# A change to a kernel

A Trainium2 kernel in Tile. Each change is traced through the code before it is run; then its result is given, and at the end why.

## The inputs

From the reference program:

~~~python
kernel_name = 'mk_gnn_ffn_d1_gnn_r8_7d8d88'
~~~

The reference program's inputs, by name, type and shape:

~~~text
x: float32 [1250, 512]
src: int32 [40000]
dst: int32 [40000]
L0_gnn_W1: float32 [512, 16]
L0_gnn_b1: float32 [16]
L0_gnn_W2: float32 [16, 512]
L0_gnn_b2: float32 [512]
L0_ffn_Wr: float32 [512, 8]
L0_ffn_br: float32 [8]
L0_ffn_W1: float32 [8, 512, 256]
L0_ffn_b1: float32 [8, 256]
L0_ffn_W2: float32 [8, 256, 512]
L0_ffn_b2: float32 [8, 512]
~~~

## The kernel

This version passes the check below.

~~~python
from contextlib import ExitStack
import concourse.bass as bass
import concourse.tile as tile
from concourse import mybir
from concourse.masks import make_identity
from concourse._compat import with_exitstack
F32 = mybir.dt.float32
F32R = mybir.dt.float32r
BF16 = mybir.dt.bfloat16
F16 = mybir.dt.float16
I32 = mybir.dt.int32
AF = mybir.ActivationFunctionType
ALU = mybir.AluOpType
AX = mybir.AxisListType
PSUM = bass.MemoryType.PSUM
DRAM = bass.MemoryType.DRAM
P = 125
NT = 10
N = P * NT
NCH = 320
BLOCKS = [(0, 128, 8, 0), (128, 128, 12, 8)]
SPANS = [(0, 64, 6, 8), (64, 128, 8, 6), (128, 192, 10, 4), (192, 256, 12, 4), (256, 320, 4, 8)]
JOBS = [[(0, 0), (0, 2), (0, 4)], [(1, 0), (1, 2), (1, 4)], [(1, 6), (1, 8)], [(0, 6)], [(1, 10)]]
NREL = 20
G = 16
PADL = 6
BW = 636
D = 512
KD = D // 128
F = 16
NE = 8
H = 256
EPS = 1e-5
LNC = [(0, 500), (500, 1000), (1000, 1250)]
C_R, C_W, C_M = F, F + NE, F + NE + F + 1
NA = C_M + 1
NS = 17
NS0 = 14
KZ = 65
NX = NA - C_R
DX = D + 2
NW = D + NX
@with_exitstack
def gnn_ffn_kernel(
    ctx: ExitStack,
    tc: tile.TileContext,
    x: bass.AP,
    xT: bass.AP,
    src: bass.AP,
    dst: bass.AP,
    g_w1: bass.AP,
    g_b1: bass.AP,
    g_w2: bass.AP,
    g_b2: bass.AP,
    f_wr: bass.AP,
    f_br: bass.AP,
    f_w1: bass.AP,
    f_b: bass.AP,
    f_w2: bass.AP,
    out: bass.AP,
):
    nc = tc.nc
    V = nc.vector
    A = nc.scalar
    MM = nc.tensor.matmul
    ctx.enter_context(tc.manual_schedule())
    ctx.enter_context(nc.allow_low_precision(reason="whole numbers, exact in their types"))
    const = ctx.enter_context(tc.tile_pool(name="const", bufs=1))
    dram = ctx.enter_context(tc.tile_pool(name="dram", bufs=1, space=DRAM))
    res = ctx.enter_context(tc.tile_pool(name="res", bufs=1))
    ps = ctx.enter_context(tc.tile_pool(name="ps", bufs=1, space=PSUM))
    rp = ctx.enter_context(tc.tile_pool(name="rp", bufs=1))
    build = ExitStack()
    Cp = build.enter_context(tc.tile_pool(name="Cp", bufs=1, side="right"))
    wk = build.enter_context(tc.tile_pool(name="wk", bufs=1, side="right"))
    edges = ExitStack()
    ed = edges.enter_context(tc.tile_pool(name="ed", bufs=1, side="right"))
    first = ExitStack()
    xp = first.enter_context(tc.tile_pool(name="xp", bufs=1))
    wtile = const.tile([128, 512], BF16, name="wtile")
    V.memset(wtile, 0.0)
    act0 = const.tile([128, 1], F32, name="act0")
    V.memset(act0, 1.0)
    A.activation(act0, act0, AF.Sqrt)
    def keep_warm(dest, n):
        for _ in range(n):
            MM(dest, wtile[:, :128], wtile[:, :dest.shape[1]], start=True, stop=True)
    pwarm = ps.tile([128, 512], F32, name="pwarm", tag="A", bufs=3)
    keep_warm(pwarm, 6)
    EDGES = {"src": src, "dst": dst}
    def load_edges(i, name, b):
        m = (64 + 128 * b) % NCH
        nc.sync.dma_start(i[:, b], EDGES[name][m * P:(m + 128) * P].rearrange("(q p) -> q p", p=P))
    idx = {name: ed.tile([128, 3, P], I32, name=f"idx_{name}") for name in EDGES}
    for name in EDGES:
        load_edges(idx[name], name, 0)
    wa = const.tile([128, KD, NA], F32, name="wa")
    w17 = xp.tile([F + 1, D], F32, name="w17", tag="junk")
    nc.sync.dma_start(w17[:F], g_w2)
    nc.sync.dma_start(w17[F:], g_b2[None, :])
    nc.sync.dma_start(wa[:, :, :F], g_w1.rearrange("(k p) f -> p k f", p=128))
    nc.sync.dma_start(wa[:, :, C_R:C_W], f_wr.rearrange("(k p) e -> p k e", p=128))
    xs = xp.tile([P, NT, D], F32, name="xs")
    xTs = xp.tile([128, KD, N], F32, name="xTs")
    for name, T0, T1 in (("x", 0, 2), ("x", 2, 3), ("T", 0, 1), ("x", 3, 5), ("T", 1, 2), ("T", 2, 3)):
        if name == "x":
            for p0, p1 in ((0, 112), (112, P)):
                nc.sync.dma_start(
                    xs[p0:p1, 2 * T0:2 * T1, :].rearrange("p (T j) d -> p T (j d)", j=2),
                    x.rearrange("(T p j) d -> p T (j d)", j=2, p=P)[p0:p1, T0:T1])
            if T0 == 0:
                for b in (1, 2):
                    for e in EDGES:
                        load_edges(idx[e], e, b)
        else:
            n0, n1 = LNC[T0]
            nc.sync.dma_start(xTs[:, :, n0:n1], xT[:, :, n0:n1])
    w1 = res.tile([128, NE, KD, H], F32R, name="w1")
    for e in range(NE):
        nc.sync.dma_start(w1[:, e].bitcast(F32), f_w1[e].rearrange("(k p) h -> p k h", p=128))
    dd = dram.tile([N, DX], F32, name="dd")
    nc.sync.dma_start(dd[:, :D], x)
    ident = const.tile([128, 128], F32, name="ident")
    make_identity(nc, ident)
    iota_row = const.tile([128, 128], F32, name="iota_row")
    nc.gpsimd.iota(iota_row, pattern=[[1, 128]], base=0, channel_multiplier=0,
                   allow_small_or_imprecise_dtypes=True)
    identb = const.tile([128, 128], BF16, name="identb")
    A.copy(identb, ident)
    iota16 = ed.tile([128, 128, G], BF16, name="iota16")
    A.copy(iota16[:, :64], iota_row[:, :64, None].to_broadcast([128, 64, G]))
    nc.gpsimd.iota(iota16[:, 64:], pattern=[[1, 64], [0, G]], base=64, channel_multiplier=0,
                   allow_small_or_imprecise_dtypes=True)
    olo = [ed.tile([P, 128, G], BF16, name=f"olo{i}") for i in range(2)]
    ocb = [ed.tile([P, 120, G], BF16, name=f"ocb{i}") for i in range(2)]
    for i in range(2):
        nc.gpsimd.memset(olo[i][:, P:, :], 0.0)
    ones512 = ed.tile([128, 128], F32, name="ones512")
    nc.gpsimd.memset(ones512, 1.0 / D)
    nc.gpsimd.memset(wa[:, :, C_M:], 1.0 / D)
    one = const.tile([128, 1], F32, name="one")
    nc.gpsimd.memset(one, 1.0)
    eps = const.tile([128, 1], F32, name="eps")
    nc.gpsimd.memset(eps, EPS)
    onesb = const.tile([128, 128], BF16, name="onesb")
    nc.gpsimd.memset(onesb, 1.0)
    iota_x = ed.tile([128, BW], F16, name="iota_x")
    nc.gpsimd.iota(iota_x, pattern=[[1, BW]], base=-PADL, channel_multiplier=0,
                   allow_small_or_imprecise_dtypes=True)
    iota_p = const.tile([128, 1], F32, name="iota_p")
    nc.gpsimd.iota(iota_p, pattern=[[0, 1]], base=0, channel_multiplier=1,
                   allow_small_or_imprecise_dtypes=True)
    ta = const.tile([P, NT], F32, name="ta")
    nc.gpsimd.iota(ta.rearrange("p (T j) -> p T j", j=2), pattern=[[250, 5], [1, 2]], base=1,
                   channel_multiplier=2, allow_small_or_imprecise_dtypes=True)
    iota_s = const.tile([P, NS, NT], F32, name="iota_s")
    nc.gpsimd.iota(iota_s, pattern=[[1, NS], [0, NT]], base=0, channel_multiplier=0,
                   allow_small_or_imprecise_dtypes=True)
    iota_r = rp.tile([P, 128, NT], BF16, name="iota_r")
    nc.gpsimd.iota(iota_r, pattern=[[1, 128], [0, NT]], base=0, channel_multiplier=0,
                   allow_small_or_imprecise_dtypes=True)
    gb1 = const.tile([P, F], F32, name="gb1")
    br = const.tile([P, NE], F32, name="br")
    wraw = rp.tile([KZ, NW], F32, name="wraw")
    nc.gpsimd.memset(wraw[:, :D], 0.0)
    def late_loads():
        nc.sync.dma_start(gb1, g_b1[None, :].to_broadcast([P, F]))
        nc.sync.dma_start(br, f_br[None, :].to_broadcast([P, NE]))
        for i in range(3):
            nc.sync.dma_start(wraw[16 * i:16 * i + 16, :D], g_w2)
        for i in (48, 64):
            nc.sync.dma_start(wraw[i:i + 1, :D], g_b2[None, :])
    reset = rp.tile([P, NE, NT], BF16, name="reset")
    reset_e = rp.tile([P, NT, NE], BF16, name="reset_e")
    tri = rp.tile([P, 128], BF16, name="tri")
    ones9 = rp.tile([128, NE + 1], F32, name="ones9")
    nti = rp.tile([128, NE + 1], I32, name="nti")
    wst = rp.tile([KZ, NW], F32R, name="wst")
    wT = rp.tile([128, KD, KZ], F32, name="wT")
    z = rp.tile([P, NT, KZ], F32, name="z")
    def small_constants():
        V.tensor_scalar(tri, iota_row[:P], iota_p[:P], -1.0, op0=ALU.is_le, op1=ALU.mult)
        V.memset(reset, 1.0)
        V.memset(reset_e, 1.0)
        V.memset(ones9, 1.0)
        V.memset(nti, 0)
        V.memset(reset[:, :, 0:1], 0.0)
        V.memset(reset_e[:, :, 0:1], 0.0)
        V.memset(z[:, :, 48:KZ], 0.0)
        V.memset(z[:, :, 48:KZ:16], 1.0)
        V.memset(a2[:, :, F:], 1.0)
    def weights_turn():
        pwT = ps.tile([128, KD, KZ], F32, name="pwT", tag="A", bufs=3)
        for k in range(KD):
            nc.tensor.transpose(pwT[:, k, :], wraw[:, k * 128:(k + 1) * 128], ident[:KZ, :KZ])
        A.copy(wT, pwT)
    def weights_router():
        pwr = ps.tile([KZ, NX], F32, name="pwr", tag="A", bufs=3)
        for k in range(KD):
            MM(pwr, wT[:, k, :], wa[:, k, C_R:], start=(k == 0), stop=(k == KD - 1))
        A.copy(wraw[:, D:], pwr)
        A.copy(wst, wraw)
    def weights_low():
        V.tensor_sub(wst[32:49], wraw[32:49], wst[32:49].bitcast(F32))
    def split_index(t, i, b):
        V.tensor_scalar(t["q"][:, b], i[:, b], -124.5, 1.0 / 250, op0=ALU.add, op1=ALU.mult)
        V.tensor_scalar(t["half"][:, b], i[:, b], 1, None, op0=ALU.arith_shift_right)
        V.tensor_scalar(t["par"][:, b], i[:, b], 1, None, op0=ALU.bitwise_and)
        V.scalar_tensor_tensor(t["lo"][:, b], t["q"][:, b], -float(P), t["half"][:, b],
                               op0=ALU.mult, op1=ALU.add)
        V.scalar_tensor_tensor(t["hi"][:, b], t["q"][:, b], 2.0, t["par"][:, b], op0=ALU.mult,
                               op1=ALU.add)
    def index_tiles(pool, name):
        return {n: pool.tile([128, 3, P], dt, name=f"{n}_{name}")
                for n, dt in (("q", I32), ("half", I32), ("par", I32), ("lo", BF16), ("hi", BF16))}
    def by_edge(v, e, name, b0, b1):
        m0, m1 = 128 * b0, min(128 * b1, NCH)
        p_ = ps.tile([P, m1 - m0], v.dtype, name=f"pe_{name}{b0}", tag="m", bufs=3)
        for b in range(b0, b1):
            n = min(128, NCH - 128 * b)
            nc.tensor.transpose(p_[:, 128 * b - m0:128 * b - m0 + n], v[:n, b, :],
                                identb[:n, :n])
        A.copy(e[:, m0:m1], p_)
    def bc(v, n=F):
        return v[:, :, None].to_broadcast([P, NT, n])
    phc = res.tile([P, NT, NA], F32, name="phc")
    ss = res.tile([P, NT], F32, name="ss")
    a2 = res.tile([P, NT, F + 1], F32, name="a2")
    x1 = res.tile([P, 2, NT], F32, name="x1")
    r1 = res.tile([P, 2, NT], F32, name="r1")
    sc = res.tile([P, NT], F32, name="sc")
    dinv = r1[:, 0]
    dinv2 = res.tile([P, NT], F32, name="dinv2")
    NR = BLOCKS[-1][2] + BLOCKS[-1][3]
    C = Cp.tile([128, NR, 10, 128], BF16, name="C")
    B = [Cp.tile([128, 2, BW], BF16, name=f"B{b}") for b in range(2)]
    cnt = [Cp.tile([128, W // 2, 2], BF16, name=f"cnt{b}") for b, (_, _, W, _) in enumerate(BLOCKS)]
    flag = ed.tile([1, 1], I32, name="flag")
    found = ed.tile([128, 1], F32, name="found")
    by_src = index_tiles(ed, "f")
    dm2 = ed.tile([128, 3], I32, name="dm2")
    nd20 = ed.tile([128, 3], F32, name="nd20")
    rel10 = ed.tile([128, 3, P], BF16, name="rel10")
    cb = ed.tile([128, 3, P], BF16, name="cb")
    e_lo, e_cb, e_rel = [ed.tile([P, NCH], BF16, name=n) for n in ("e_lo", "e_cb", "e_rel")]
    def edges_split(b0, b1):
        V.tensor_scalar(dm2[:, b0:b1], idx["dst"][:, b0:b1, 0], 1, None, op0=ALU.arith_shift_right)
        split_index(by_src, idx["src"], slice(b0, b1))
        V.tensor_scalar(nd20[:, b0:b1], dm2[:, b0:b1], -20.0, None, op0=ALU.mult)
    def edges_window(b0, b1):
        for b in range(b0, b1):
            A.activation(rel10[:, b], idx["dst"][:, b], AF.Identity, scale=10.0,
                         bias=nd20[:, b:b + 1])
    def edges_lo(b0, b1):
        by_edge(by_src["lo"], e_lo, "lo", b0, b1)
    def edges_cb(b0, b1):
        V.tensor_add(cb[:, b0:b1], rel10[:, b0:b1], by_src["hi"][:, b0:b1])
    edges_split(0, 1)
    edges_window(0, 1)
    edges_lo(0, 1)
    edges_cb(0, 1)
    pw = ps.tile([128, KD, F + 1], F32, name="pw", tag="m", bufs=3)
    for k in range(KD):
        nc.tensor.transpose(pw[:, k, :], w17[:, k * 128:(k + 1) * 128], ident[:F + 1, :F + 1])
    A.copy(wa[:, :, C_W:C_M], pw)
    keep_warm(pwarm, 1)
    by_edge(cb, e_cb, "cb", 0, 1)
    keep_warm(pwarm, 3)
    pc = ps.tile([128, C_M], F32, name="pc", tag="m", bufs=3)
    for k in range(KD):
        MM(pc, ones512, wa[:, k, :C_M], start=(k == 0), stop=(k == KD - 1))
    def onehot_lo(i):
        g = G * i
        V.tensor_tensor(olo[i % 2][:, :P, :], e_lo[:, None, g:g + G].to_broadcast([P, P, G]),
                        iota16[:P, :P, :], op=ALU.is_equal)
    late_loads()
    groups = [(m, W, nb) for m0, m1, W, nb in SPANS for m in range(m0, m1, G)]
    chains = []
    def step(n):
        for _ in range(n):
            while chains:
                c = chains.pop(0)
                try:
                    next(c)
                except StopIteration:
                    continue
                chains.append(c)
                break
    def onehots(i, n):
        g, W, nb = groups[i]
        onehot_lo(i)
        step(n)
        V.tensor_tensor(ocb[i % 2][:, :10 * W, :],
                        e_cb[:, None, g:g + G].to_broadcast([P, 10 * W, G]),
                        iota16[:P, :10 * W, :], op=ALU.is_equal)
        step(n)
    def between(i):
        if i == FIRST:
            loops(0)
            psq = ps.tile([NT, P], F32, name="psq", tag="ph")
            nc.tensor.transpose(psq, x1[:, 0], ident[:P, :P])
            A.copy(sqT, psq)
        if i == FIRST + 1:
            add_b1()
        for _ in range(BETWEEN.get(i, 0)):
            next(pairs)
    def counts(i, warm=0):
        g, W, nb = groups[i]
        for s in range(0, G, nb):
            n = min(nb, G - s)
            if s == G - nb:
                between(i)
            pb = ps.tile([128, n, 10 * W], F32, name=f"pb{g}_{s}", tag="A", bufs=3)
            if s == 0:
                keep_warm(pb.rearrange("p c n -> p (c n)"), warm)
            for c in range(n):
                MM(pb[:, c, :], olo[i % 2][:, :, s + c], ocb[i % 2][:, :10 * W, s + c],
                   start=True, stop=True)
            m = g + s
            if m < 256:
                m0, _, _, r0 = BLOCKS[m // 128]
                A.copy(C[:, r0:r0 + W, :, m - m0:m - m0 + n].rearrange("p r h c -> p (r h) c"),
                       pb.rearrange("p c n -> p n c"))
            else:
                for b, (_, _, Wb, r0) in enumerate(BLOCKS):
                    A.copy(C[:, r0 + Wb - 2:r0 + Wb, :, m - 256:m - 256 + n].rearrange(
                        "p r h c -> p (r h) c"),
                        pb[:, :, 20 * b:20 * b + 20].rearrange("p c n -> p n c"))
    xw = ed.tile([NA, N], F32, name="xw")
    phs = {}
    nx0 = ed.tile([P, NT], F32, name="nx0")
    for t in range(0, NT, 2):
        nc.gpsimd.tensor_scalar(nx0[:, t:t + 2], xs[:, t:t + 2, 0], -1.0, None, op0=ALU.mult)
    def ln_w1(i):
        c, k = divmod(i, KD)
        n0, n1 = LNC[c]
        if k == 0:
            phs[c] = ps.tile([NA, 512], F32, name=f"ph{c}", tag=("ph", "pa")[c % 2])
        MM(phs[c][:, :n1 - n0], wa[:, k, :], xTs[:, k, n0:n1], start=(k == 0), stop=(k == KD - 1))
        if k == KD - 1:
            A.copy(xw[:, n0:n1], phs[c][:, :n1 - n0])
    def ln_turn():
        pt = ps.tile([P, NT, NA], F32, name="pt", tag="pa")
        for t in range(NT):
            nc.tensor.transpose(pt[:, t, :], xw[:, t * P:t * P + P], ident[:NA, :NA])
        A.copy(phc, pt)
    junk = xp.tile([P, D], F32, name="junk", tag="junk")
    def ln_square(t):
        A.activation(junk, xs[:, t, :], AF.Square, bias=nx0[:, t:t + 1], accum_out=ss[:, t:t + 1])
    dmB = ed.tile([128, 2, 2], F32, name="dmB")
    def count_rel(b, pcnt):
        m0, n, W, r0 = BLOCKS[b]
        ohr = ed.tile([P, W, 128], BF16, name=f"ohr{b}", tag=("t0f", "ohr")[b])
        for w0, w1_, c0, c1, m, v0 in ((0, W - 2, 0, 128, m0, 0), (W - 2, W, 64, 128, m0, W - 2),
                                      (W - 2, W, 0, 64, 256 - 0, 2 * b)):
            nw, nc_ = w1_ - w0, c1 - c0
            V.tensor_tensor(
                ohr[:, w0:w1_, c0:c1].rearrange("p w (g i) -> p w g i", i=G),
                e_rel[:, m + c0:m + c1].rearrange("p (g i) -> p g i", i=G)[:, None].to_broadcast(
                    [P, nw, nc_ // G, G]),
                iota16[:P, 10 * v0:10 * (v0 + nw):10, None, :].to_broadcast([P, nw, nc_ // G, G]),
                op=ALU.is_equal)
        for r in range(W):
            MM(pcnt[:, r0 + r:r0 + r + 1], ohr[:, r, :], onesb[:P, :1], start=True, stop=True)
        A.copy(cnt[b].rearrange("p r j -> p (r j)"), pcnt[:, r0:r0 + W])
        for i in range(2):
            V.tensor_scalar(B[b][:, i], iota_x, dmB[:, b, i:i + 1], None, op0=ALU.is_equal)
    def place(b, r, t):
        o = PADL + P * t - r // 2
        return B[b][:, int(r == BLOCKS[b][2] - 2), o:o + 128]
    def degree(pdeg, t):
        ops = [(b, r) for job in JOBS for b, r in job]
        for i, (b, r) in enumerate(ops):
            MM(pdeg[:, t, :], place(b, r, t), cnt[b][:, r // 2, :], start=(i == 0),
               stop=(i == len(ops) - 1))
    h3 = [p.tile([P, NT, 3, F], BF16, name=f"h3_{i}") for i, p in enumerate((ed, wk))]
    hf = wk.tile([P, NT, F], F32, name="hf")
    rest = wk.tile([P, NT, F], F32, name="rest")
    b1t = ed.tile([NT, NT, F], F32, name="b1t")
    nc.gpsimd.affine_select(
        out=b1t, in_=gb1[:NT, None, :].to_broadcast([NT, NT, F]), compare_op=ALU.is_equal,
        fill=0.0, base=0, pattern=[[-1, NT], [0, F]], channel_multiplier=1)
    sqT = ed.tile([NT, P], F32, name="sqT")
    pa = {}
    sums = {}
    def first_parts():
        yield V.tensor_add(dm, phc[:, :, C_M], nx0)
        yield V.tensor_mul(dm, dm, dm)
        yield V.scalar_tensor_tensor(ss, dm, -float(D), ss, op0=ALU.mult, op1=ALU.add)
        yield A.activation(x1[:, 1], ss, AF.Sqrt, scale=1.0 / D, bias=eps[:P])
        yield
        yield V.reciprocal(r1, x1)
        yield V.tensor_mul(sc, r1[:, 0], r1[:, 1])
        V.tensor_mul(h3[0][:, :, 0, :], phc[:, :, :F], bc(sc))
        yield V.tensor_mul(hf, phc[:, :, :F], bc(sc))
        yield V.tensor_sub(rest, hf, h3[0][:, :, 0, :])
        yield V.tensor_copy(h3[0][:, :, 1, :], rest)
        yield V.tensor_sub(h3[0][:, :, 2, :], rest, h3[0][:, :, 1, :])
        V.tensor_mul(dinv2, dinv, dinv)
    def window_sums(layer, q, cuts=(0, NT)):
        for _ in window_pairs(layer, (q,), cuts):
            pass
    def window_pairs(layer, jobs, cuts=(0, NT)):
        for q in jobs:
            py = sums[q] = ps.tile([128, 6, 3, F], F32, name=f"py{layer}_{q}", tag="m", bufs=3)
            for h0, h1 in zip(cuts, cuts[1:]):
                for i, (b, r) in enumerate(JOBS[q]):
                    for j in range(2):
                        for h in range(h0, h1):
                            MM(py[:, 2 * i + j].rearrange("p c f -> p (c f)"),
                               C[:P, BLOCKS[b][3] + r + j, h, :],
                               h3[layer][:, h].rearrange("p c f -> p (c f)"),
                               start=(h == 0 and i == 0 and j == 0), stop=(h == NT - 1),
                               skip_group_check=True)
                    yield
    def window_parts(layer, q, py):
        nr = 2 * len(JOBS[q])
        y = wk.tile([128, 6, F], F32, name=f"y{layer}_{q}", tag="y", bufs=5)
        y3 = wk.tile([128, 6, 3, F], BF16, name=f"y3{layer}_{q}", tag="y3", bufs=5)
        yield V.tensor_reduce(y[:, :nr], py[:, :nr].rearrange("p r c f -> p r f c"), axis=AX.X,
                              op=ALU.add)
        yield V.tensor_copy(y3[:, :nr, 0, :], y[:, :nr])
        yield V.tensor_sub(y[:, :nr], y[:, :nr], y3[:, :nr, 0, :])
        yield V.tensor_copy(y3[:, :nr, 1, :], y[:, :nr])
        yield V.tensor_sub(y3[:, :nr, 2, :], y[:, :nr], y3[:, :nr, 1, :])
        ready.append((layer, q, y3))
    ready = []
    def put_together():
        for layer, q, y3 in ready:
            for i, (b, r) in enumerate(JOBS[q]):
                for t in range(5):
                    MM(pa[layer][:, t].rearrange("p j c f -> p (j c f)"), place(b, r, t),
                       y3[:, 2 * i:2 * i + 2].rearrange("p j c f -> p (j c f)"), start=False,
                       stop=(q == len(JOBS) - 1 and i == len(JOBS[q]) - 1), skip_group_check=True)
        ready.clear()
    def loops(layer):
        pa[layer] = ps.tile([128, 5, 2, 3, F], F32, name=f"pa{layer}", tag="pa")
        MM(pa[layer].rearrange("p t j c f -> p (t j c f)"), identb[:P],
           h3[layer].rearrange("p t c f -> p (t c f)"), start=True, stop=False,
           skip_group_check=True)
    def add_b1():
        MM(pa[0][:P].rearrange("p t j c f -> p (t j) c f")[:, :, 0, :], sqT, b1t, start=False,
           stop=False, skip_group_check=True)
    HALVES = (slice(0, 6), slice(6, NT))
    def halves(*ops):
        for op in ops:
            for h in HALVES:
                op(h)
    def layer_sums(layer):
        def op(h):
            V.tensor_reduce(hf[:, h], pa[layer][:P].rearrange("p t j c f -> p (t j) f c")[:, h],
                            axis=AX.X, op=ALU.add)
        return op
    dm = ed.tile([P, NT], F32, name="dm")
    LN = {3: (0, 1), 4: (2, 3), 5: (4,), 6: (5,), 7: (6,), 8: (7,), 9: (8,), 10: (9, 10), 11: (11,)}
    FIRST = 15
    BETWEEN = {15: 1}
    PAIRS = {16: 2, 17: 2, 18: 2, 19: 1}
    SQUARES = {0: (1,), 1: (2,), 2: (3,), 3: (4, 5, 6), 4: (7,), 5: (8,), 6: (9,)}
    WARM = (2, 2, 4, 6, 0, 0, 0, 0, 0, 0, 0, 0, 3, 3, 3, 3, 1, 0, 0, 0)
    pairs = window_pairs(0, (0, 1, 2))
    keep_warm(pwarm, 4)
    ln_square(0)
    for i in range(len(groups)):
        onehots(i, 1 if i < 12 else 2)
        if i == 1:
            edges_split(1, 3)
            V.tensor_sub(wa[:, :, :C_M], wa[:, :, :C_M],
                         pc[:, None, :].to_broadcast([128, KD, C_M]))
        if i == 12:
            ln_turn()
        if i == 1:
            edges_window(1, 3)
        counts(i, WARM[i])
        for t in SQUARES.get(i, ()):
            ln_square(t)
        for k in LN.get(i, ()):
            ln_w1(k)
        if i == 2:
            edges_lo(1, 3)
            edges_cb(1, 3)
            by_edge(rel10, e_rel, "rel", 0, 3)
            by_edge(cb, e_cb, "cb", 1, 3)
            V.tensor_copy(dmB, dm2[:, :2, None].to_broadcast([128, 2, 2]))
            for b in range(2):
                V.tensor_scalar(dmB[:64, b, 1:], dm2[:64, 2:], float(b - BLOCKS[b][2] // 2 + 1),
                                None, op0=ALU.add)
            pcnt = ps.tile([128, NREL], F32, name="pcnt", tag="m", bufs=3)
        if i in (3, 4):
            count_rel(i - 3, pcnt)
        if i == 7:
            V.tensor_reduce(found, pcnt, axis=AX.X, op=ALU.add)
            pv = ps.tile([1, 1], F32, name="pv", tag="m", bufs=3)
            MM(pv, found, one, start=True, stop=True)
        if i == 9:
            V.tensor_scalar(flag, pv, -1.0, float(NCH * P), op0=ALU.mult, op1=ALU.add)
        if i == 6:
            pdeg = ps.tile([128, 5, 2], F32, name="pdeg", tag="m", bufs=3)
            for t in range(5):
                degree(pdeg, t)
            A.activation(x1[:, 0], pdeg[:P].rearrange("p t j -> p (t j)"), AF.Sqrt, bias=one[:P])
        if i == 13:
            general = nc.values_load(flag[0:1, 0:1], min_val=0, max_val=NCH * P)
        if i == 12:
            chains.append(first_parts())
            first.close()
            wp = ctx.enter_context(tc.tile_pool(name="wp", bufs=1, reuse_waits="tile"))
            w2 = wp.tile([128, NE, 2, D], F32R, name="w2")
            for e in range(NE):
                nc.sync.dma_start(w2[:, e].bitcast(F32),
                                  f_w2[e].rearrange("(m p) o -> p m o", p=128))
        for _ in range(PAIRS.get(i, 0)):
            next(pairs)
    chains += [window_parts(0, q, sums[q]) for q in range(2)]
    step(99)
    for q in (3, 4):
        window_sums(0, q)
    edges.close()
    hp = ctx.enter_context(tc.tile_pool(name="hp", bufs=1, reuse_waits="tile"))
    w1h = hp.tile([128, NE, KD, H], F32R, name="w1h")
    w2h = hp.tile([128, NE, 2, D], F32R, name="w2h")
    W = ((w1, w1h), (w2, w2h))
    def less_high(layer, *es):
        w, wh = W[layer - 1]
        for e in es:
            A.activation(wh[:, e], w[:, e].bitcast(F32), AF.Copy, scale=-1.0)
    def low(layer, *es):
        w, wh = W[layer - 1]
        for e in es:
            nc.gpsimd.dma_start(w[:, e].bitcast(F32), wh[:, e].bitcast(F32), accum_op=ALU.add)
    def low_here(layer, *es):
        w, wh = W[layer - 1]
        for e in es:
            V.tensor_add(w[:, e], w[:, e].bitcast(F32), wh[:, e].bitcast(F32))
    def split(layer, *es):
        for e in es:
            less_high(layer, e)
            low(layer, e)
    split(1, 0, 1)
    put_together()
    split(1, 2, 3)
    chains += [window_parts(0, q, sums[q]) for q in range(2, len(JOBS))]
    step(99)
    put_together()
    weights_turn()
    less_high(2, 4)
    weights_router()
    split(1, 4, 5, 6, 7)
    split(2, 0, 1, 2)
    less_high(2, 3)
    small_constants()
    pwarm = ps.tile([128, 512], F32, name="pwarm1", tag="A", bufs=3)
    keep_warm(pwarm, 6)
    def scaled(dest):
        return lambda h: V.scalar_tensor_tensor(
            dest[:, h], hf[:, h], 0.0,
            dinv2[:, h, None].to_broadcast([P, h.stop - h.start, F]), op0=ALU.max, op1=ALU.mult)
    halves(layer_sums(0), scaled(rest), scaled(h3[1][:, :, 0, :]),
           lambda h: V.tensor_sub(rest[:, h], rest[:, h], h3[1][:, h, 0, :]),
           lambda h: V.tensor_copy(h3[1][:, h, 1, :], rest[:, h]),
           lambda h: V.tensor_sub(h3[1][:, h, 2, :], rest[:, h], h3[1][:, h, 1, :]))
    window_sums(1, 0, (0, 6, NT))
    loops(1)
    for q in range(1, len(JOBS)):
        window_sums(1, q)
    for q in range(len(JOBS)):
        chains.append(window_parts(1, q, sums[q]))
        if q == 0:
            low_here(2, 4)
            weights_low()
        step(2 if q > 1 else 4)
    step(99)
    put_together()
    halves(layer_sums(1), lambda h: V.tensor_mul(
        a2[:, h, :F], hf[:, h], dinv[:, h, None].to_broadcast([P, h.stop - h.start, F])))
    pwarm = ps.tile([128, 512], F32, name="pwarm2", tag="A", bufs=3)
    keep_warm(pwarm, 4)
    def general_path():
        with ExitStack() as gs:
            ga = gs.enter_context(tc.tile_pool(name="ga", bufs=1))
            gw = gs.enter_context(tc.tile_pool(name="gw", bufs=2))
            eg = {}
            for name in ("src", "dst"):
                i = ga.tile([128, 3, P], I32, name=f"gidx_{name}")
                for b in range(3):
                    load_edges(i, name, b)
                t = index_tiles(ga, f"g{name}")
                split_index(t, i, slice(0, 3))
                eg[name] = []
                for v in ("lo", "hi"):
                    e = ga.tile([P, NCH], F32, name=f"ge_{v}{name}")
                    by_edge(t[v], e, f"g{v}{name}", 0, 3)
                    eg[name].append(e)
            def onehots(name, m, dt):
                lo, hi = eg[name]
                o = gw.tile([P, P], dt, name=f"o{name}{m}", tag=f"o{name}{dt}")
                V.tensor_scalar(o, iota_row[:P, :P], lo[:, m:m + 1], None, op0=ALU.is_equal)
                oh = gw.tile([P, NT], dt, name=f"oh{name}{m}", tag=f"oh{name}{dt}")
                V.tensor_scalar(oh, iota_row[:P, :NT], hi[:, m:m + 1], None, op0=ALU.is_equal)
                return o, oh
            pdeg = ps.tile([P, NT], F32, name="gpdeg", tag="ph")
            for m in range(NCH):
                o, oh = onehots("dst", m, BF16)
                MM(pdeg, o, oh, start=(m == 0), stop=(m == NCH - 1))
            gd = ga.tile([P, NT], F32, name="gd")
            V.tensor_scalar(gd, pdeg, 1.0, None, op0=ALU.add)
            A.activation(gd, gd, AF.Sqrt)
            V.reciprocal(gd, gd)
            V.tensor_mul(sc, gd, r1[:, 1])
            hs = ga.tile([P, NT, F], F32, name="ghs")
            V.tensor_mul(hs, phc[:, :, :F], bc(sc))
            h3 = ga.tile([P, NT, 3, F], BF16, name="gh3")
            rest = ga.tile([P, NT, F], F32, name="grest")
            for layer in range(2):
                V.tensor_copy(h3[:, :, 0, :], hs)
                V.tensor_sub(rest, hs, h3[:, :, 0, :])
                V.tensor_copy(h3[:, :, 1, :], rest)
                V.tensor_sub(h3[:, :, 2, :], rest, h3[:, :, 1, :])
                acc = ps.tile([P, NT, F], F32, name=f"gacc{layer}", tag="pa")
                for m in range(NCH):
                    o, oh = onehots("src", m, BF16)
                    pT = ps.tile([P, P], BF16, name=f"pT{layer}_{m}", tag="m", bufs=3)
                    nc.tensor.transpose(pT, o, identb[:P, :P])
                    oT = gw.tile([P, P], BF16, name=f"oT{layer}_{m}", tag="oT")
                    A.copy(oT, pT)
                    pg = ps.tile([P, NT, 3 * F], F32, name=f"pg{layer}_{m}", tag="A", bufs=3)
                    MM(pg.rearrange("p t f -> p (t f)"), oT, h3.rearrange("p t c f -> p (t c f)"),
                       start=True, stop=True)
                    pick = gw.tile([P, NT, 3 * F], F32, name=f"pick{layer}_{m}", tag="pick", bufs=1)
                    V.tensor_mul(pick, pg, bc(oh, 3 * F))
                    msg = gw.tile([P, F], F32, name=f"msg{layer}_{m}", tag="msg")
                    V.tensor_reduce(msg, pick.rearrange("p t (c f) -> p f c t", c=3), axis=AX.XY,
                                    op=ALU.add)
                    od, odh = onehots("dst", m, F32)
                    put = gw.tile([P, NT, F], F32, name=f"put{layer}_{m}", tag="put")
                    V.tensor_mul(put, bc(odh), msg[:, None, :].to_broadcast([P, NT, F]))
                    MM(acc.rearrange("p t f -> p (t f)"), od, put.rearrange("p t f -> p (t f)"),
                       start=(m == 0), stop=(m == NCH - 1))
                V.tensor_add(hs, acc, hs)
                V.tensor_mul(hs, hs, bc(gd))
                if layer == 0:
                    V.tensor_add(hs, hs, gb1[:, None, :].to_broadcast([P, NT, F]))
                    V.scalar_tensor_tensor(hs, hs, 0.0, bc(gd), op0=ALU.max, op1=ALU.mult)
            V.tensor_copy(a2[:, :, :F], hs)
    build.close()
    with tc.If(general > 0):
        general_path()
    fa = ctx.enter_context(tc.tile_pool(name="fa", bufs=1, reuse_waits="tile"))
    route = ExitStack()
    rt = route.enter_context(tc.tile_pool(name="rt", bufs=1, side="right", reuse_waits="tile"))
    MASK = -4096
    pwarm = ps.tile([128, 512], F32, name="pwarm3", tag="A", bufs=3)
    keep_warm(pwarm, 2)
    halves(
        lambda h: V.tensor_scalar(
            z[:, h, :64].rearrange("p t (i f) -> p t i f", f=32)[:, :, :, :F].bitcast(I32),
            a2[:, h, None, :F].to_broadcast([P, h.stop - h.start, 2, F]).bitcast(I32), MASK, None,
            op0=ALU.bitwise_and),
        lambda h: V.tensor_sub(z[:, h, F:32], a2[:, h, :F], z[:, h, :F]))
    zT = rt.tile([KZ, NT, P], F32R, name="zT")
    pax = ps.tile([P, NT, NX], F32, name="pax", tag="pa")
    def turn_z(t0, t1, copy):
        pz = ps.tile([KZ, 4, P], F32, name=f"pzT{t0}", tag="m", bufs=3)
        for t in range(t0, t1):
            nc.tensor.transpose(pz[:, t - t0, :], z[:, t, :], ident[:P, :P])
        copy(zT[:, t0:t1, :], pz[:, :t1 - t0, :])
    xd = rt.tile([P, NT, D], F32, name="xd")
    def add_d(t, engine):
        po = ps.tile([P, D], F32, name=f"pz{t}", tag="A", bufs=3)
        MM(po, zT[:, t, :], wst[:, :D], start=True, stop=True)
        (A.copy if engine is A else V.tensor_copy)(xd[:, t, :], po)
        if t % 2:
            nc.gpsimd.dma_start(
                dd[125 * (t - 1):125 * (t + 1), :D].rearrange("(p j) d -> p j d", j=2),
                xd[:, t - 1:t + 1, :], accum_op=ALU.add)
    turn_z(0, 2, A.copy)
    turn_z(2, 6, V.tensor_copy)
    add_d(0, A)
    add_d(1, V)
    turn_z(6, 10, A.copy)
    add_d(2, A)
    add_d(3, A)
    for t in range(NT):
        MM(pax[:, t, :], zT[:, t, :], wst[:, D:], start=True, stop=True)
    st = rt.tile([P, NT, 2], F32, name="st")
    qf = rt.tile([P, NT, F + 2], F32, name="qf")
    V.tensor_copy(qf[:, :, F + 1], ss)
    V.scalar_tensor_tensor(qf[:, :, :F + 1], phc[:, :, C_W:C_M], 2.0, pax[:, :, NE:NE + F + 1],
                           op0=ALU.mult, op1=ALU.add)
    lg = rt.tile([P, NT, NE], F32, name="lg")
    V.tensor_add(lg, pax[:, :, :NE], phc[:, :, C_R:C_W])
    V.tensor_mul(qf[:, :, :F + 1], qf[:, :, :F + 1], a2)
    V.tensor_add(st[:, :, 0], pax[:, :, NX - 1], phc[:, :, C_M])
    sd = rt.tile([P, NT], F32, name="sd")
    V.tensor_reduce(sd, qf, axis=AX.X, op=ALU.add)
    A.activation(sd, sd, AF.Sqrt, scale=1.0 / D, bias=eps[:P])
    add_d(4, A)
    V.reciprocal(st[:, :, 1], sd)
    for j in range(2):
        nc.sync.dma_start(dd[:, D:].rearrange("(T p j) d -> j p T d", p=P, j=2)[j],
                          st.rearrange("p (T j) d -> j p T d", j=2)[j])
    for t in range(5, NT):
        add_d(t, A)
    less_high(2, 5, 6, 7)
    low(2, 3)
    bs = rt.tile([P, NT, NE], F32, name="bs")
    V.tensor_mul(bs, br[:, None, :].to_broadcast([P, NT, NE]), bc(sd, NE))
    V.tensor_add(lg, lg, bs)
    best = rt.tile([P, NT], F32, name="best")
    V.tensor_reduce(best, lg, axis=AX.X, op=ALU.max)
    key = rt.tile([P, NT, NE], F32, name="key")
    V.tensor_tensor(key, lg, bc(best, NE), op=ALU.is_equal)
    seen = rt.tile([P, NT, NE], F32, name="seen")
    V.tensor_tensor_scan(seen.rearrange("p t e -> p (t e)"),
                         reset_e.rearrange("p t e -> p (t e)"),
                         key.rearrange("p t e -> p (t e)"), 0.0, op0=ALU.mult, op1=ALU.add)
    mask = rt.tile([P, NE, NT], BF16, name="mask")
    V.scalar_tensor_tensor(mask.rearrange("p e t -> p t e"), seen, 1.0, key, op0=ALU.is_equal,
                           op1=ALU.mult)
    run = rt.tile([P, NE, NT], BF16, name="run")
    V.tensor_tensor_scan(run.rearrange("p e t -> p (e t)"), reset.rearrange("p e t -> p (e t)"),
                         mask.rearrange("p e t -> p (e t)"), 0.0, op0=ALU.mult, op1=ALU.add)
    prk = ps.tile([128, NE, NT], F32, name="prk", tag="m", bufs=3)
    MM(prk.rearrange("p e t -> p (e t)"), onesb[:P], run.rearrange("p e t -> p (e t)"),
       start=True, stop=False)
    MM(prk.rearrange("p e t -> p (e t)"), tri, mask.rearrange("p e t -> p (e t)"),
       start=False, stop=True)
    pn = ps.tile([128, NE], F32, name="pn", tag="m", bufs=3)
    MM(pn, onesb[:P], run[:, :, NT - 1], start=True, stop=True)
    mine = rt.tile([P, NE, NT], F32, name="mine")
    V.tensor_mul(mine, prk[:P], mask)
    rk = rt.tile([P, NT], F32, name="rk")
    V.tensor_reduce(rk, mine.rearrange("p e t -> p t e"), axis=AX.X, op=ALU.add)
    V.tensor_scalar(nti[:, 1:], pn, 63.5, 1.0 / 128, op0=ALU.add, op1=ALU.mult)
    rki = rt.tile([P, NT], I32, name="rki")
    V.tensor_scalar(rki, rk, -63.5, 1.0 / 128, op0=ALU.add, op1=ALU.mult)
    base = rt.tile([128, NE + 1], F32, name="base")
    V.tensor_tensor_scan(base, ones9, nti, 0.0, op0=ALU.mult, op1=ALU.add)
    slb = rt.tile([P, NT], BF16, name="slb")
    V.scalar_tensor_tensor(slb, rki, -128.0, rk, op0=ALU.mult, op1=ALU.add)
    V.tensor_mul(mine, base[:P, :NE, None].to_broadcast([P, NE, NT]), mask)
    ohr = rt.tile([P, 128, NT], F16, name="ohr")
    V.tensor_tensor(ohr, slb[:, None, :].to_broadcast([P, 128, NT]), iota_r, op=ALU.is_equal)
    sl = rt.tile([P, NT], F32, name="sl")
    V.tensor_reduce(sl, mine.rearrange("p e t -> p t e"), axis=AX.X, op=ALU.add)
    ge = rt.tile([128, NS, NE], F32, name="ge")
    V.tensor_tensor(ge, iota_row[:, :NS, None].to_broadcast([128, NS, NE]),
                    base[:, None, 1:].to_broadcast([128, NS, NE]), op=ALU.is_ge)
    V.tensor_add(sl, sl, rki)
    ej = rt.tile([128, NS], F32, name="ej")
    V.tensor_reduce(ej, ge, axis=AX.X, op=ALU.add)
    oht = rt.tile([P, NS, NT], F32, name="oht")
    V.tensor_tensor(oht, sl[:, None, :].to_broadcast([P, NS, NT]), iota_s, op=ALU.is_equal)
    V.tensor_scalar(ej, ej, float(NE - 1), None, op0=ALU.min)
    tv = rt.tile([P, NS, NT], F16, name="tv")
    V.tensor_mul(tv, oht, ta[:, None, :].to_broadcast([P, NS, NT]))
    ptk = ps.tile([128, NS], F32, name="ptk", tag="m", bufs=3)
    for t in range(NT):
        MM(ptk, ohr[:, :, t], tv[:, :, t], start=(t == 0), stop=(t == NT - 1))
    pwarm = ps.tile([128, 512], F32, name="pwarm4", tag="A", bufs=3)
    keep_warm(pwarm, 16)
    gix = fa.tile([128, NS], I32, name="gix")
    V.tensor_scalar(gix, ptk, -1.0, 0.0, op0=ALU.add, op1=ALU.max)
    eji = fa.tile([1, NS + 3], I32, name="eji")
    V.tensor_copy(eji[:, :NS], ej[0:1])
    V.tensor_copy(eji[:, NS:NS + 1], base[0:1, NE:])
    emp = rt.tile([128, NS], F32, name="emp")
    V.tensor_scalar(emp, ptk, 0.0, 8192.0, op0=ALU.is_equal, op1=ALU.mult)
    six = fa.tile([128, NS], I32, name="six")
    V.scalar_tensor_tensor(six, ptk, -1.0, emp, op0=ALU.add, op1=ALU.add)
    route.close()
    fp = ctx.enter_context(tc.tile_pool(name="fp", bufs=2, side="right", reuse_waits="tile"))
    ejs = fa.tile([1, NS], I32, name="ejs")
    scatters = []
    S = {}
    def gather(j):
        S["xg", j] = fa.tile([128, DX], F32, name=f"xg{j}", tag="xg", bufs=6)
        nc.gpsimd.indirect_dma_start(
            out=S["xg", j], out_offset=None, in_=dd,
            in_offset=bass.IndirectOffsetOnAxis(ap=gix[:, j:j + 1], axis=0))
    def biases(j):
        e = nc.sync.value_load((eji if j == 0 else ejs)[0:1, j:j + 1], min_val=0, max_val=NE - 1)
        S["b", j] = fa.tile([128, H + D], F32, name=f"b{j}", tag="b", bufs=4)
        nc.sync.dma_start(S["b", j], f_b[bass.ds(e, 1)].to_broadcast([128, H + D]))
    def norm(j, parts=1):
        xg = S["xg", j]
        S["xn", j] = fp.tile([128, D], F32, name=f"xn{j}", tag="xn", bufs=3)
        for i in range(parts):
            c = slice(i * D // parts, (i + 1) * D // parts)
            V.tensor_scalar(S["xn", j][:, c], xg[:, c], xg[:, D:D + 1], xg[:, D + 1:],
                            op0=ALU.subtract, op1=ALU.mult)
        if j == 0:
            V.tensor_copy(ejs, eji[:, :NS])
    def add_b2(j):
        xg = S["xg", j][:, :D]
        V.tensor_add(xg, xg, S["b", j][:, H:])
    def load_e(j):
        S["e", j] = nc.values_load(eji[0:1, j:j + 1], engines=(mybir.EngineType.PE,), min_val=0,
                                   max_val=NE - 1, skip_runtime_bounds_check_because=(
                                       "it is the least of a count and NE - 1"))
    def turn_x(j, parts=1):
        S["xT", j] = xT_ = fp.tile([128, 3, KD, 128], F32R, name=f"xT{j}", tag="xT")
        n = KD // parts
        for i in range(parts):
            pt = ps.tile([128, n, 128], F32, name=f"pt{j}_{i}", tag="A", bufs=3)
            for k in range(n):
                c = (i * n + k) * 128
                nc.tensor.transpose(pt[:, k, :], S["xn", j][:, c:c + 128], ident)
            r = slice(i * n, (i + 1) * n)
            A.copy(xT_[:, 0, r], pt)
            V.tensor_sub(xT_[:, 2, r], pt, xT_[:, 0, r].bitcast(F32))
    def turn_sign(j):
        A.activation(S["xT", j][:, 1], S["xT", j][:, 0].bitcast(F32), AF.Copy, scale=-1.0)
    def layer1(j, between=None):
        p1 = ps.tile([128, H], F32, name=f"p1{j}", tag="m", bufs=3)
        for i, w in enumerate((w1h, w1, w1h)):
            for k in range(KD):
                MM(p1, S["xT", j][:, i, k, :], w[:, bass.ds(S["e", j], 1), k, :],
                   start=(i == 0 and k == 0), stop=(i == 2 and k == KD - 1))
            if i == 0 and between:
                between()
        S["h", j] = fp.tile([128, H], F32, name=f"h{j}", tag="h")
        V.tensor_sub(S["h", j], p1, S["b", j][:, :H])
    def turn_h(j):
        p_ = ps.tile([128, 2, 128], F32, name=f"ph{j}", tag="m", bufs=3)
        for m in range(2):
            nc.tensor.transpose(p_[:, m, :], S["h", j][:, m * 128:(m + 1) * 128], ident)
        S["hT", j] = hT = fp.tile([128, 3, 2, 128], F32R, name=f"hT{j}", tag="hT")
        A.activation(hT[:, 0], p_, AF.Relu, scale=-1.0)
        V.scalar_tensor_tensor(hT[:, 2], p_, 0.0, hT[:, 0].bitcast(F32), op0=ALU.min, op1=ALU.add)
        A.activation(hT[:, 1], hT[:, 0].bitcast(F32), AF.Copy, scale=-1.0)
    def layer2(j, after=None, between=None, columns=D):
        hT = S["hT", j]
        ot = fp.tile([128, D], F32, name=f"ot{j}", tag="ot", bufs=3)
        for c in range(0, D, columns):
            cs = slice(c, c + columns)
            p2 = ps.tile([128, columns], F32, name=f"p2{j}_{c}", tag="A", bufs=3)
            for i, w in enumerate((w2, w2h, w2h)):
                for m in range(2):
                    MM(p2, hT[:, i, m, :], w[:, bass.ds(S["e", j], 1), m, cs],
                       start=(i == 0 and m == 0), stop=(i == 2 and m == 1))
                if i == 0 and c == 0 and after:
                    after()
                if i == 1 and between:
                    between()
            V.tensor_add(ot[:, cs], S["xg", j][:, cs], p2)
        s_ = nc.gpsimd.indirect_dma_start(
            out=out, out_offset=bass.IndirectOffsetOnAxis(ap=six[:, j:j + 1], axis=0),
            in_=ot, in_offset=None, bounds_check=N - 1, oob_is_err=False)
        for o in scatters:
            tc.declare_no_dep(s_.ins, o.ins, reason="rows of other tokens")
        scatters.append(s_)
    def ffn(j0, j1):
        def on(f, j, **k):
            if j0 <= j < j1:
                f(j, **k)
        for j in range(j0 - 5, j1):
            on(gather, j + 5)
            if j + 3 == 0:
                low_here(2, 5, 6, 7)
            if j0 < j < j1 - 1:
                turn_h(j)
            on(norm, j + 3, parts=1 + (j + 3 == 0))
            on(biases, j + 3)
            if j < j0:
                on(load_e, j + 3)
            if j + 1 > j0:
                on(turn_x, j + 2)
                on(turn_sign, j + 2)
                on(layer1, j + 1, between=(lambda: turn_h(j)) if j == j0 else None)
            elif j + 1 == j0:
                layer1(j0, between=lambda: turn_x(j0 + 1))
                turn_sign(j0 + 1)
            elif j + 2 == j0:
                turn_x(j0, parts=2)
                turn_sign(j0)
            on(add_b2, j + 1)
            after = (lambda: load_e(j + 3)) if j + 3 < j1 else None
            if j == j1 - 2:
                layer2(j, between=lambda: turn_h(j + 1))
            elif j == j1 - 1:
                layer2(j, columns=D // 2)
            else:
                on(layer2, j, after=after)
    ffn(0, NS0)
    more = nc.values_load(eji[0:1, NS:NS + 1], min_val=0, max_val=NS)
    with tc.If(more > NS0):
        ffn(NS0, NS)
_INS = [
    "x", "xT", "src", "dst", "L0_gnn_W1", "L0_gnn_b1", "L0_gnn_W2", "L0_gnn_b2", "L0_ffn_Wr",
    "L0_ffn_br", "L0_ffn_W1", "L0_ffn_b", "L0_ffn_W2",
]
def kernel(**inputs):
    import numpy as np
    import concourse.bacc as bacc
    from concourse.bass_utils import run_bass_kernel_spmd
    nc = bacc.Bacc("TRN2", target_bir_lowering=False, num_devices=1)
    x = np.asarray(inputs["x"]).reshape(5, P, 2, KD, 128)
    inputs = dict(inputs, xT=x.transpose(4, 3, 0, 2, 1).reshape(128, KD, NT * P),
                  L0_ffn_b=np.concatenate([np.asarray(inputs["L0_ffn_b1"]),
                                           np.asarray(inputs["L0_ffn_b2"])], axis=1))
    arrays, args = {}, []
    for name in _INS:
        a = np.ascontiguousarray(inputs[name])
        arrays[f"in_{name}"] = a
        args.append(nc.dram_tensor(f"in_{name}", a.shape, mybir.dt.from_np(a.dtype),
                                   kind="ExternalInput").ap())
    out = nc.dram_tensor("out", (N, D), F32, kind="ExternalOutput").ap()
    with tile.TileContext(nc) as tc:
        gnn_ffn_kernel(tc, *args, out)
    r = run_bass_kernel_spmd(nc, [arrays], core_ids=[0])
    return r.results[0]["out"]
~~~

## The check

Each version is built for the chip and then run in the instruction-level simulator with its race detector on. The run must end, and the outputs must be finite and agree with the reference within bounds. A version can fail by a data race, a semaphore race, a deadlock, NaN or inf, wrong values, a read of memory that it has not written, or a refusal by the build. The simulator fills memory that was never written with NaN and refuses most reads of bytes that still belong to an earlier tile. Tile gives a tile its slot at its first write; tiles of one tag take their slots in the order in which the code first writes them, while other ready work may be reordered; a deadlock over slots is found when the kernel is built.

## Change 1, to the kernel above

~~~diff
--- before.py
+++ after.py
@@ -86,7 +86,7 @@
         for _ in range(n):
             MM(dest, wtile[:, :128], wtile[:, :dest.shape[1]], start=True, stop=True)
     pwarm = ps.tile([128, 512], F32, name="pwarm", tag="A", bufs=3)
-    keep_warm(pwarm, 6)
+    keep_warm(pwarm, 7)
     EDGES = {"src": src, "dst": dst}
     def load_edges(i, name, b):
         m = (64 + 128 * b) % NCH
@@ -94,8 +94,11 @@
     idx = {name: ed.tile([128, 3, P], I32, name=f"idx_{name}") for name in EDGES}
     for name in EDGES:
         load_edges(idx[name], name, 0)
+    for b in (1, 2):
+        for name in EDGES:
+            load_edges(idx[name], name, b)
     wa = const.tile([128, KD, NA], F32, name="wa")
-    w17 = xp.tile([F + 1, D], F32, name="w17", tag="junk")
+    w17 = xp.tile([F + 1, D], F32, name="w17")
     nc.sync.dma_start(w17[:F], g_w2)
     nc.sync.dma_start(w17[F:], g_b2[None, :])
     nc.sync.dma_start(wa[:, :, :F], g_w1.rearrange("(k p) f -> p k f", p=128))
@@ -108,10 +111,6 @@
                 nc.sync.dma_start(
                     xs[p0:p1, 2 * T0:2 * T1, :].rearrange("p (T j) d -> p T (j d)", j=2),
                     x.rearrange("(T p j) d -> p T (j d)", j=2, p=P)[p0:p1, T0:T1])
-            if T0 == 0:
-                for b in (1, 2):
-                    for e in EDGES:
-                        load_edges(idx[e], e, b)
         else:
             n0, n1 = LNC[T0]
             nc.sync.dma_start(xTs[:, :, n0:n1], xT[:, :, n0:n1])
@@ -259,16 +258,20 @@
     edges_window(0, 1)
     edges_lo(0, 1)
     edges_cb(0, 1)
-    pw = ps.tile([128, KD, F + 1], F32, name="pw", tag="m", bufs=3)
-    for k in range(KD):
-        nc.tensor.transpose(pw[:, k, :], w17[:, k * 128:(k + 1) * 128], ident[:F + 1, :F + 1])
-    A.copy(wa[:, :, C_W:C_M], pw)
-    keep_warm(pwarm, 1)
+    keep_warm(pwarm, 2)
     by_edge(cb, e_cb, "cb", 0, 1)
-    keep_warm(pwarm, 3)
-    pc = ps.tile([128, C_M], F32, name="pc", tag="m", bufs=3)
-    for k in range(KD):
-        MM(pc, ones512, wa[:, k, :C_M], start=(k == 0), stop=(k == KD - 1))
+    keep_warm(pwarm, 4)
+    def weights_centered():
+        pw = ps.tile([128, KD, F + 1], F32, name="pw", tag="m", bufs=3)
+        for k in range(KD):
+            nc.tensor.transpose(pw[:, k, :], w17[:, k * 128:(k + 1) * 128],
+                                ident[:F + 1, :F + 1])
+        A.copy(wa[:, :, C_W:C_M], pw)
+        pc = ps.tile([128, C_M], F32, name="pc", tag="m", bufs=3)
+        for k in range(KD):
+            MM(pc, ones512, wa[:, k, :C_M], start=(k == 0), stop=(k == KD - 1))
+        V.tensor_sub(wa[:, :, :C_M], wa[:, :, :C_M],
+                     pc[:, None, :].to_broadcast([128, KD, C_M]))
     def onehot_lo(i):
         g = G * i
         V.tensor_tensor(olo[i % 2][:, :P, :], e_lo[:, None, g:g + G].to_broadcast([P, P, G]),
@@ -465,13 +468,13 @@
         onehots(i, 1 if i < 12 else 2)
         if i == 1:
             edges_split(1, 3)
-            V.tensor_sub(wa[:, :, :C_M], wa[:, :, :C_M],
-                         pc[:, None, :].to_broadcast([128, KD, C_M]))
         if i == 12:
             ln_turn()
         if i == 1:
             edges_window(1, 3)
         counts(i, WARM[i])
+        if i == 2:
+            weights_centered()
         for t in SQUARES.get(i, ()):
             ln_square(t)
         for k in LN.get(i, ()):
~~~

### Trace

1. The hunks in order.
   - `keep_warm(pwarm, 6)` becomes 7: one more matmul into `pwarm` (PSUM, tag "A").
   - The loads of `idx[...]` for b=1 and b=2 move in front of the weight and `x` loads. `w17` loses `tag="junk"`, so pool `xp` gains a slot.
   - The old place of those edge loads is deleted.
   - The `pw` transposes, the copy into `wa[:, :, C_W:C_M]`, the `pc` matmuls and the `tensor_sub` go into `weights_centered()`. Warm counts there become 2 and 4.
   - The `tensor_sub` at i == 1 is removed, and `weights_centered()` is called at i == 2 after `counts(2, 4)`.

2. Extra warm matmuls. `keep_warm` writes `pwarm` from `wtile`, memset before. Each has `start=True, stop=True` and nobody reads the result. `pwarm` is [128, 512] F32, exactly one bank. The last write of this tile is still `keep_warm(pwarm, 4)` in front of the loop, before the first `pb` is written. No live interval changes its end. This closes.

3. Edge loads. `load_edges` computes m = (64 + 128b) % 320: b=0 gives 64..192, b=1 gives 192..320, b=2 gives 448 % 320 = 128, so 128..256. The last number needs a check against the by-edge use: 64 + 256 = 320, and 320 % 320 = 0, so b=2 reads 0..128, of which `by_edge` uses n = 320 - 256 = 64. The first result for b=2 was an addition slip; 0..128 stands. The new loop calls the same function with the same (name, b) pairs, each once. All six writes reach disjoint slices `i[:, b]` of the two tiles. `edges_split(0, 1)` reads only b=0, and `edges_split(1, 3)` at i == 1 reads b=1,2, now written even earlier in the code. Who writes those bytes before the first read: the moved loads, tracked by Tile under the same tile. Closed.

4. Does `w17` still hold its data at its late read? Formerly `w17` and `junk` shared one slot, and all reads of `w17` came before `ln_square(0)` wrote `junk`. Now the reads come at i == 2, while `ln_square(0)` precedes the loop and squares 1, 2 follow counts 0 and 1. With the shared slot, that write of `junk` would have waited for a later read of `w17`. The diff gives `w17` its own default tag, while `junk = xp.tile(..., tag="junk")` stays alone in its slot. `first.close()` happens at i == 12, ten trips after the last read of `w17`. The suspicion is answered by the removed tag.

5. Does the new 2048-byte slot fit? Bytes per partition, padded to 32:
   - `const`: 1024+32+672+512+512+256+32+32+256+32+64+704+64+32 = 4224.
   - `res`: 32768 for `w1`, 1696 for `phc`, 64+704+96+96+64+64 = 35552.
   - `rp`: 2560+2176+160+160+256+64+64+2176+1056+2624 = 11296.
   - `xp`: 20480+20000+2048+2048 = 44576.
   - `Cp`: 51200+5120+64 = 56384. `wk`: 960+640+640+1920+2880 = 7040.
   - `ed`: 46816, with `olo` 8192, `ocb` 7680, `iota16` 4096, `xw` 5024, the two `ohr` tiles 5120, index tiles 9056 and the small ones.
   
   The sum is 205888. The Trainium skill's SBUF page gives 224 KiB less 16 KiB of descriptor scratch, about 208 KiB. The margin is about 6,900 bytes. After `first.close()` the pool `wp` takes 32768 in place of `xp`, so later phases see no growth.

6. Who consumes `wa`, and is it centred first? Between the old place and i == 2 the code reads `wa` nowhere: `ln_w1` runs from `LN = {3: (0, 1), ...}`, the first trip being i=3. In trip 2 the call precedes `LN.get(2, ())`, which is empty. At i=3, `ln_w1(0)` reads `wa[:, 0, :]` with all 42 columns: 0..15 and 16..23 by DMA, 24..40 by the copy of `pw`, 41 by `memset(wa[:, :, C_M:])`. The subtraction covers 0..40. Inside the function the order is copy of `pw`, `pc` over `:C_M`, subtraction. A mean of unwritten columns would need `pc` before the copy, which the text excludes. Last reads: `ln_w1(11)` at i=11 and `weights_router` after the loop, both with centred values as before.

7. Tag "m", 3 bufs. New order of first writes: `pe_lo0`, `pe_cb0`, `pw`, `pc`, `pe_lo1`, `pe_rel0`, `pe_cb1`, `pcnt`, `pdeg`, `pv`. `pc` takes the slot of `pe_lo0`, whose reader `A.copy(e_lo...)` is long issued. `pe_lo1` waits for `pe_cb0`'s copy, `pe_rel0` for `A.copy(wa..., pw)`, and `pe_cb1` for the `tensor_sub` on `pc`. Each reader stands earlier in the code. `pcnt` then lives until `found` at i == 7, with `pdeg` at i == 6 beside it: two of three slots.

8. Can the engines form a cycle in trip 2? PE: counts of group 2, transposes of `w17`, `pc` matmuls waiting on ScalarE's copy. ScalarE: copies of `pb`, then the copy of `pw`, then `ln_square(3)`. VectorE: `onehots(2)`, the subtraction, then `edges_cb(1, 3)`. Every wait points backwards in code order. The sync queue's loads of `w17` wait for no compute, as its slot is fresh.

9. Operands and names. `weights_centered` closes over `w17`, `wa`, `ident`, `ones512`, all defined and open; `ones512` sits in `ed`, closed after the loop. `pc` and `pw` are named nowhere else. The subtraction has one PSUM input and one SBUF input, which the Trainium skill's PSUM page allows. `pw` is 272 bytes and `pc` 164, each inside one bank, and the `pc` group opens with `start=True` at k=0 in its own bank.

10. Weighing. The riskiest access is the late read of `w17` after `junk` has been written, closed by the dropped `tag="junk"` and the about 6,900 bytes of room. The next is `ln_w1(0)` at i=3, closed by the call in trip 2 before the LN loop. No fault is left standing, so a pass is expected.

Verdict before the run: it passes the check (chance of passing: 95 in 100).

### Result

The version passed the check.

## Why change 1 passed

A near version deadlocked:

~~~text
DeadlockException: Deadlock detected!
Tile pb16_8_305 (needed by I-306, InstMatmult from kernel.py::320) is waiting for a slot of tag 'A' of pool 'ps' (bufs=3); all of that tag's slots are held by pb0_0_259, pb0_8_271, pb16_0_293.
Tile junk_242 (needed by I-256, InstActivation from kernel.py::352) is waiting for a slot of tag 'junk' (without tag= or offset=, a tile's tag is its name) of pool 'xp' (bufs=1); all of that tag's slots are held by w17_105.
If the tiles on a line above must be live at the same time, raise bufs= for their tag or give some of them another tag.
  line 912, in kernel: with tile.TileContext(nc) as tc:
~~~

From that version to this one:

~~~diff
--- before.py
+++ after.py
@@ -99,5 +99,5 @@
             load_edges(idx[name], name, b)
     wa = const.tile([128, KD, NA], F32, name="wa")
-    w17 = xp.tile([F + 1, D], F32, name="w17", tag="junk")
+    w17 = xp.tile([F + 1, D], F32, name="w17")
     nc.sync.dma_start(w17[:F], g_w2)
     nc.sync.dma_start(w17[F:], g_b2[None, :])
~~~

The easiest place to break was the life of `w17`. `weights_centered()` now reads it in trip 2, while `ln_square(0)` writes `junk` before the loop. The change gives `w17` its own slot: `w17 = xp.tile([F + 1, D], F32, name="w17")`.

The near version differs only by `tag="junk"` on that line. Its message says that `junk_242` waits for the one slot of tag 'junk', held by `w17_105`, and that `pb16_8_305` waits for tag 'A', held by `pb0_0_259`, `pb0_8_271` and `pb16_0_293`. The code joins the two. The ScalarE copies that free the `pb` tiles stand behind `ln_square(0)`, and the `w17` transposes stand on TensorE behind the matmul into `pb16_8`. Under `manual_schedule()` that order likely stays as written, so each side waits for the other. The slot rule comes from the message and the code.

The passing kernel shares the slot safely because its `pw` transposes come before `ln_square(0)`.

The late centring also holds. The call stands in trip 2, and the first `ln_w1` reads `wa` in trip 3. The extra 2048 bytes fit: 205888 bytes of about 208 KiB, the limit being the Trainium skill's SBUF page.

On a chip. No chip run of this version is shown, and a pass in the simulator leaves that open.

The trace in hindsight. Step 4 decided it: it saw that a shared slot would make the `junk` write wait for a later read of `w17`, which is the near version's wait. It did not follow the chain through the `pb` tiles; step 8 checked the engine order without that sharing.

Step 3 is false where it says "b=2 gives 448 % 320 = 128, so 128..256". The start is (64 + 256) % 320 = 0, so 0..128, which the same step then states.

The recount of step 5 agrees: `ed` 46816, total 205888, margin about 6,900. The result settles the doubts over space, the order of tag "m" and the late centring, for the build and the simulator.

To carry over. When the reads of a tile move later, check every tile that shares its tag: if another one is first written after this tile and before the moved reads, on an in-order queue, and those reads depend on work behind that write, then in that order the slot must be separate, and its bytes must fit.
